# A change to a kernel

A Trainium2 kernel in raw Bass. Each change is traced through the code before it is run; then its result is given, and at the end why.

## The inputs

The reference program's inputs, by name, type and shape:

~~~text
x: float32 [4, 128, 128, 128]
L0_conv_ln0_g: float32 [128]
L0_conv_ln0_b: float32 [128]
L0_conv_ln1_g: float32 [128]
L0_conv_ln1_b: float32 [128]
L0_conv_ln2_g: float32 [128]
L0_conv_ln2_b: float32 [128]
L0_conv_W_out: float32 [128, 128]
L0_conv_W_whiten: float32 [128, 128]
L0_conv_W_key: float32 [512, 128]
L0_conv_W_recep: float32 [128, 128]
L0_conv_W_value: float32 [128, 512]
L0_ffn_router_w: float32 [128, 8]
L0_ffn_router_b: float32 [8]
L0_ffn_expert_w: float32 [8, 128, 128]
L0_ffn_expert_b: float32 [8, 128]
~~~

## The kernel

This version passes the check below. Parts that the changes do not touch are left out, as marked.

~~~python
from contextlib import ExitStack
import concourse.bass as bass
from concourse import mybir
P = 128
TILES = 4
TOKENS = TILES * P
SLOTS = 2
UNROLL = 4
ACT = mybir.ActivationFunctionType
ALU = mybir.AluOpType
F32 = mybir.dt.float32
F32R = mybir.dt.float32r
U32 = mybir.dt.uint32
EPS_CHANNEL = 1e-6
EPS = 1e-5
DEPTH = 7
FIRST_LOOPED = 9
X, T0, T1, X1 = range(4)
Y_TURN = 3
Z3_TURN, Z2_TURN = 0, 1
TANH_BLOCK = 2
SCALAR_CHUNK = 1
def metaformer_layer(
    nc: bass.Bass,
    x: bass.AP,
    ln0_g: bass.AP,
# ... lines 27 to 42 left out
):
    B, C, H, W = x.shape
    HID = w_key_t.shape[1]
    HB = HID // P
    E = router_w.shape[1]
    HALF = E // 2
    PER_IMAGE = H * W // TOKENS
    GROUPS = B * PER_IMAGE
    CHUNKS = 2 * TILES
    assert C == P and H * W % TOKENS == 0 and HALF * P == TOKENS and HB == 4 and E == 8
    ROUNDS = (GROUPS - 3 - FIRST_LOOPED) // UNROLL
# ... lines 54 to 57 left out
    with ExitStack() as ctx:
        def sb(name, shape, dt=F32):
            return ctx.enter_context(nc.sbuf_tensor(name, shape, dt))
        def sem(name):
            return ctx.enter_context(nc.semaphore(name))
        bank = [ctx.enter_context(nc.psum_tensor(f"bank{i}", [P, TOKENS], F32)) for i in range(8)]
        turn_a, turn_b, value, att = bank[0], bank[1], bank[2], bank[7]
        hidden = [bank[3], bank[4], bank[5], bank[6]]
        expert_means, rout_means = (bank[2], bank[6]), bank[7][:, 0:router_w.shape[1]]
        expert_ring = [bank[2], bank[7], bank[5], bank[6]]
        def tiled(t):
            return t[:].rearrange("p (t c) -> p t c", t=TILES)
        ident = sb("ident", [P, P])
# ... lines 71 to 74 left out
        expert_ids = sb("expert_ids", [P, 2, E])
# ... lines 76 to 78 left out
        g1_col, b1_col, g2_col, b2_col, b2_less_g2 = (cols[:, i:i + 1] for i in range(5))
# ... lines 80 to 83 left out
        exp_hi = sb("exp_hi", [P, E * C], F32R)
        exp_lo = sb("exp_lo", [P, E * C], F32R)
# ... lines 86 to 94 left out
        full = sb("full", [P, HID + C])
# ... lines 96 to 106 left out
        z1 = sb("z1", [P, TILES, C])
        silu = sb("silu", [P, TOKENS])
        t1 = sb("t1", [P, UNROLL, TILES, C])
        z2 = sb("z2", [P, TILES, C])
        z2_full = sb("z2_full", [P, TOKENS])
# ... lines 112 to 116 left out
        gated_kv = sb("gated_kv", [P, TOKENS])
        x1 = sb("x1", [P, UNROLL, TILES, C])
        z3 = sb("z3", [P, TILES, C])
        z3_hi = sb("z3_hi", [P, TOKENS], F32R)
        z3_lo = sb("z3_lo", [P, TOKENS], F32R)
# ... lines 122 to 125 left out
        top_id = sb("top_id", [P, TILES, 2])
        logit_gap = sb("logit_gap", [P, TILES])
        gap_tanh = sb("gap_tanh", [P, TILES])
        top_prob = sb("top_prob", [P, TILES, 2])
        one_hot = sb("one_hot", [P, TILES, 2, E])
        gates = sb("gates", [P, TILES, E])
        weighted = sb("weighted", [P, UNROLL, E, TOKENS])
        paced = sb("paced", [P, 2, UNROLL])
        y_out = sb("y_out", [P, SLOTS, TOKENS])
# ... lines 135 to 143 left out
        y_stored = [sem(f"y_stored{i}") for i in range(SLOTS)]
        x_turned, z1_turned, z2_turned, z3_turned = (sem(n) for n in ("x_turned", "z1_turned", "z2_turned", "z3_turned"))
        att_done, recep_done, value_done, router_done, y_turned = (
            sem(n) for n in ("att_done", "recep_done", "value_done", "router_done", "y_turned"))
        key_done = sem("key_done")
        experts_done = sem("experts_done")
        x_tok_ready, z1_ready, silu_ready, z2_ready, z2_hi_ready = (
            sem(n) for n in ("x_tok_ready", "z1_ready", "silu_ready", "z2_ready", "z2_hi_ready"))
        z2_full_ready = sem("z2_full_ready")
        relu_ready, squared_ready = sem("relu_ready"), sem("squared_ready")
        gate_ready, z3_ready, z3_hi_ready, gap_tanh_ready, y_ready = (
            sem(n) for n in ("gate_ready", "z3_ready", "z3_hi_ready", "gap_tanh_ready", "y_ready"))
        weighted_scalar_ready = sem("weighted_scalar_ready")
        bn_ready, var_eps_ready = sem("bn_ready"), sem("var_eps_ready")
        centred_ready, t0_ready, t1_ready, z2_lo_ready = (
            sem(n) for n in ("centred_ready", "t0_ready", "t1_ready", "z2_lo_ready"))
        gated_kv_ready, x1_ready, z3_lo_ready = (sem(n) for n in ("gated_kv_ready", "x1_ready", "z3_lo_ready"))
        logit_parts_ready, logits_ready = sem("logit_parts_ready"), sem("logits_ready")
        top_logit_ready, top_index_ready, logit_gap_ready, top_id_ready, top_prob_ready, one_hot_ready, one_hot_weighted, gates_ready = (
            sem(n) for n in ("top_logit_ready", "top_index_ready", "logit_gap_ready", "top_id_ready", "top_prob_ready",
                             "one_hot_ready", "one_hot_weighted", "gates_ready"))
        weighted_ready = sem("weighted_ready")
        rstd_t_ready, shift_t_ready = sem("rstd_t_ready"), sem("shift_t_ready")
        rstd_x1_ready, shift_x1_ready = sem("rstd_x1_ready"), sem("shift_x1_ready")
        carried_ready = sem("carried_ready")
        halves_added, quarters_added, experts_added = (
            sem(n) for n in ("halves_added", "quarters_added", "experts_added"))
        y_sum_ready = sem("y_sum_ready")
        def y_group(place):
            return swapped.get(place, place) if isinstance(place, int) else place
        def direct(g):
            return isinstance(g, int) and g >= GROUPS - 2
        def count(g, per=1, extra=0):
            return (g + 1) * per + extra
        def live(g):
            return 0 <= g < GROUPS if isinstance(g, int) else True
        def wait_for(eng, semaphore, g, per=1, extra=0):
            if live(g):
                eng.wait_ge(semaphore, count(g, per, extra))
# ... lines 183 to 190 left out
            else:
                eng.wait_ge(weighted_ready, count(g - 1, CHUNKS - 1, c + (c < SCALAR_CHUNK)))
        def statistics_rows(s):
            rows = [row for row, g in ((X, s + 1), (T0, s), (T1, s - 1), (X1, s - 3)) if live(g)]
            return (rows[0], rows[-1] + 1) if rows else None
        def run_steps(eng, step, prepare={}):
            for s in range(FIRST_LOOPED):
# ... lines 198 to 243 left out
        def _(pe):
# ... lines 245 to 281 left out
            def step(s, q):
# ... lines 283 to 289 left out
                if live(g):
                    wait_for(pe, squared_ready, g, HB)
                    if live(s - 5):
                        wait_weighted(pe, s - 5, 4)
                    else:
                        wait_for(pe, gated_kv_ready, s - 4)
                for t in range(TILES):
                    g = s - 3
                    if live(g):
# ... lines 299 to 303 left out
                    g = s - 4
                    if t == Z3_TURN and live(g):
                        wait_for(pe, z3_ready, g)
                        wait_for(pe, relu_ready, s - 3, HB)
                        turn(hidden[0], lambda t: z3[:, t, :], z3_turned)
                    g = s - 2
                    if t == Z2_TURN and live(g):
# ... lines 311 to 313 left out
                g = s - 4
                if live(g):
                    wait_for(pe, z3_lo_ready, g)
                    wait_for(pe, relu_ready, s - 3, HB)
                    for t in range(TILES):
                        tok, both_parts = slice(t * P, (t + 1) * P), hidden[1][:, t * 2 * E:(t + 1) * 2 * E]
                        pe.matmul(both_parts, z3_hi[:, tok], rout_parts[:], start=True, stop=False)
                        last = pe.matmul(both_parts[:, 0:E], z3_lo[:, tok], rout_parts[:, 0:E], start=False, stop=True)
                    last.then_inc(router_done, 1)
                g = s - 1
                if live(g):
                    wait_for(pe, z1_ready, g)
                    wait_first(pe, (weighted_ready, s - 5, CHUNKS - 1, 0), (relu_ready, s - 3, HB, 0))
                    turn(hidden[3], lambda t: z1[:, t, :], z1_turned)
                wait_for(pe, z2_lo_ready, s - 2)
                for j in range(HB):
                    g = s - 2
                    if live(g):
                        if j == 0:
                            wait_first(pe, (z3_lo_ready, s - 4, 1, 0), (relu_ready, s - 3, HB, 0))
                        elif j == 1:
                            wait_first(pe, (logit_parts_ready, s - 4, 1, 0), (relu_ready, s - 3, HB, 0))
                        elif j == 2 and live(s - 5):
                            wait_weighted(pe, s - 5, 6)
                        elif j == 3:
                            wait_first(pe, (silu_ready, s - 1, 1, 0), (relu_ready, s - 3, HB, 0))
                        cut = slice(j * P, (j + 1) * P)
                        split_product(hidden[j][:], mix_hi[:, cut], mix_lo[:, cut], z2_hi[:], z2_lo[:]).then_inc(key_done, 1)
                g = s - 1
                if live(g):
                    wait_for(pe, silu_ready, g)
                    if isinstance(g, int) and g == 0:
# ... lines 346 to 350 left out
                    for t in range(TILES):
                        last = pe.matmul(att[:, t * C:(t + 1) * C], silu[:, t * P:(t + 1) * P], wout[:], start=True, stop=True)
                    last.then_inc(att_done, 1)
                g = s - 2
                if live(g):
                    wait_for(pe, z2_full_ready, g)
                    for t in range(TILES):
                        tok = slice(t * P, (t + 1) * P)
                        last = pe.matmul(turn_a[:, t * C:(t + 1) * C], z2_full[:, tok], full[:, HID:], start=True, stop=True)
                    last.then_inc(recep_done, 1)
                for c in range(CHUNKS):
                    g = s - 4
                    if live(g):
                        t, h = divmod(c, 2)
                        if c == 0:
                            wait_first(pe, (gated_kv_ready, s - 3, 1, 0), (weighted_ready, g - 1, CHUNKS - 1, 0))
                        elif c == 1:
                            wait_first(pe, (t1_ready, s - 1, 1, 0), (weighted_ready, g - 1, CHUNKS - 1, 0))
                        elif c < 4:
                            wait_first(pe, (relu_ready, s - 2, HB, c + 1 - HB), (logits_ready, g, 1, 0))
                        else:
                            wait_weighted(pe, g, c - 4)
                        tok, cut = slice(t * P, (t + 1) * P), slice(h * TOKENS, (h + 1) * TOKENS)
                        split_product(expert_ring[c % 4][:], z3_hi[:, tok], z3_lo[:, tok], exp_hi[:, cut], exp_lo[:, cut]
                                      ).then_inc(experts_done, 1)
                    place = s - 7
                    g = y_group(place)
                    if c == Y_TURN and live(place):
                        if direct(g):
                            wait_weighted(pe, g, SCALAR_CHUNK)
                            wait_weighted(pe, g, CHUNKS - 1)
                            wait_for(pe, y_ready, place - 1)
                            turn_sum(turn_b, g % UNROLL, y_turned)
                        else:
                            wait_for(pe, y_sum_ready, g, 16)
                            wait_first(pe, (x_tok_ready, s + 1, 1, 0), (y_ready, place - 1, 1, 0))
                            slot = g % UNROLL if isinstance(g, int) else (q - 7) % UNROLL
                            turn(turn_b, lambda t: weighted[:, slot, 0, t * P:(t + 1) * P], y_turned)
            pe.wait_ge(ident_loaded, 16)
            pe.wait_ge(x_loaded[0], 16)
            turn(turn_b, lambda t: x_in[:, 0, t * P:(t + 1) * P], x_turned)
            run_steps(pe, step, {2: prepare_mix, 4: await_experts})
        @block.scalar
        def _(act):
            def normalise(dst, src, row, ready, tiles=range(TILES)):
                for t in tiles:
                    last = act.activation(dst[:, t, :], src[:, t, :], ACT.Identity,
                                          bias=shift[:, row, t:t + 1], scale=rstd[:, row, t:t + 1])
                if t == TILES - 1:
                    last.then_inc(ready, 1)
            def step(s, q):
                k = q % SLOTS
                g = s - 4
# ... lines 404 to 418 left out
                if live(g):
                    wait_for(act, z2_lo_ready, g)
                    act.activation(z2_full[:], turn_a[:], ACT.Identity, bias=1.0).then_inc(z2_full_ready, 1)
                g = s - 1
                if live(g):
                    wait_for(act, z1_turned, g)
                    wait_for(act, att_done, g - 1)
                    act.activation(silu[:], hidden[3][:], ACT.Silu, bias=b1_col, scale=g1_col).then_inc(silu_ready, 1)
                for j in range(HB + 1):
                    g = s - 2
                    if live(g):
                        if j < HB:
                            act.wait_ge(key_done, count(g - 1, HB, j + 1))
# ... lines 432 to 434 left out
                        if j > 0:
                            act.wait_ge(relu_ready, count(g - 1, HB, j))
                            act.activation(squared[:, j - 1, :], relu[:, j - 1, :], ACT.Square).then_inc(squared_ready, 1)
                    g = s - 4
                    if j == TANH_BLOCK and live(g):
                        wait_for(act, logit_gap_ready, g)
                        act.activation(gap_tanh[:], logit_gap[:], ACT.Tanh, scale=0.5).then_inc(gap_tanh_ready, 1)
                g = s - 2
                if live(g):
                    wait_for(act, recep_done, g)
                    wait_for(act, gated_kv_ready, g - 1)
                    act.activation(gate_tanh[:], turn_a[:], ACT.Tanh, scale=0.5).then_inc(gate_ready, 1)
                g = s - 4
                if live(g):
                    t, h = divmod(SCALAR_CHUNK, 2)
                    wait_for(act, gates_ready, g)
                    wait_for(act, y_turned, g - UNROLL)
                    act.wait_ge(experts_done, count(g - 1, CHUNKS, SCALAR_CHUNK + 1))
                    for e in range(HALF):
                        one = slice(e * C, (e + 1) * C)
                        last = act.activation(weighted[:, q, h * HALF + e, t * C:(t + 1) * C], expert_ring[SCALAR_CHUNK % 4][:, one], ACT.Copy,
                                              scale=gates[:, t, h * HALF + e:h * HALF + e + 1])
                    last.then_inc(weighted_scalar_ready, 1)
                g = s - 7
                if live(g):
                    wait_for(act, y_turned, g)
                    if live(g - 2):
                        act.wait_ge(y_stored[1 - k], load_count(g - 2, 1 - k))
                    act.activation(y_out[:, 1 - k, :], turn_b[:], ACT.Copy).then_inc(y_ready, 1)
                g = s - 3
                if live(g):
                    act.wait_ge(shift_x1_ready, count(g))
# ... lines 467 to 469 left out
                if live(g):
                    act.wait_ge(shift_t_ready, count(s))
                    wait_for(act, z2_turned, g - 1)
                    normalise(z2, t1[:, (q - 1) % UNROLL], T1, z2_ready, range(TILES // 2))
                g = s + 2
                if live(g):
                    wait_for(act, x_turned, g)
                    wait_for(act, carried_ready, g - UNROLL, 16)
                    act.activation(x_tok[:, (q + 2) % UNROLL], tiled(turn_b), ACT.Copy).then_inc(x_tok_ready, 1)
                g = s - 1
                if live(g):
                    normalise(z2, t1[:, (q - 1) % UNROLL], T1, z2_ready, range(TILES // 2, TILES))
            for g in range(2):
                act.wait_ge(x_turned, count(g))
                act.activation(x_tok[:, g], tiled(turn_b), ACT.Copy).then_inc(x_tok_ready, 1)
# ... lines 485 to 487 left out
        def _(dve):
# ... lines 489 to 528 left out
                    last = dve.bn_stats(bn[:, row, i, :], src[:, 2 * i:2 * i + 2, :].rearrange("p j c -> p c j"))
                return last
            moments = bn[:].rearrange("p r i (j f) -> p r (i j) f", j=2)
            def row_statistics(s, lo, hi):
                rows = slice(lo, hi)
                dve.wait_ge(bn_ready, count(s + 1))
                if not live(s - 1):
                    if live(s - 2):
                        dve.wait_ge(shift_t_ready, count(s - 1))
                    else:
                        wait_for(dve, shift_x1_ready, s - 4)
                dve.tensor_scalar(neg_mean[:, rows], moments[:, rows, :, 1], -1.0, None, ALU.mult)
                dve.scalar_tensor_tensor(var_eps[:, rows], moments[:, rows, :, 2], 1.0 / C, eps_rows[:, rows], ALU.mult, ALU.add
                                         ).then_inc(var_eps_ready, 1)
            def prepare_first():
                prepare_rows()
                wait_for(dve, x_tok_ready, 0)
                pair_statistics(x_tok[:, 0], X).then_inc(bn_ready, 1)
                row_statistics(-1, X, X + 1)
            def step(s, q):
                k = q % SLOTS
                if live(s):
# ... lines 551 to 575 left out
                        wait_for(dve, gate_ready, s - 3)
                    dve.scalar_tensor_tensor(gated_kv[:], gate_tanh[:], 1.0, value[:], ALU.add, ALU.mult
                                             ).then_inc(gated_kv_ready, 1)
                if live(s - 4):
                    parts = hidden[1][:, 0:TILES * 2 * E].rearrange("p (t e) -> p t e", t=TILES)
                    wait_for(dve, router_done, s - 4)
                    dve.tensor_copy(logit_parts[:], parts).then_inc(logit_parts_ready, 1)
# ... lines 583 to 590 left out
                        last = dve.max(top_logit[:, t, :], logits[:, t, :])
                    last.then_inc(top_logit_ready, 1)
                if live(s - 3):
                    dve.wait_ge(gated_kv_ready, count(s - 3))
                    wait_for(dve, carried_ready, s - 3, 16)
                    wait_for(dve, y_sum_ready, s - 7, 16)
                    dve.tensor_tensor(x1[:, (q - 3) % UNROLL], tiled(gated_kv), t1[:, (q - 3) % UNROLL], ALU.add).then_inc(x1_ready, 1)
                if live(s - 4):
                    dve.wait_ge(top_logit_ready, count(s - 4))
                    dve.tensor_tensor(logit_gap[:], top_logit[:, :, 1], top_logit[:, :, 0], ALU.subtract).then_inc(logit_gap_ready, 1)
                    for t in range(TILES):
                        last = dve.max_index(top_index[:, t, :], top_logit[:, t, :], logits[:, t, :])
                    last.then_inc(top_index_ready, 1)
                if live(s - 3):
                    dve.wait_ge(x1_ready, count(s - 3))
                    pair_statistics(x1[:, (q - 3) % UNROLL], X1, range(1))
                if live(s - 4):
                    dve.wait_ge(top_index_ready, count(s - 4))
                    dve.tensor_copy(top_id[:], top_index[:, :, 0:2]).then_inc(top_id_ready, 1)
                if live(s - 1):
                    wait_for(dve, att_done, s - 1)
                    dve.tensor_tensor(t1[:, (q - 1) % UNROLL], tiled(att), t0[:, 1 - k], ALU.add).then_inc(t1_ready, 1)
                if live(s - 3):
                    last_bn = pair_statistics(x1[:, (q - 3) % UNROLL], X1, range(1, TILES // 2))
                if live(s - 1):
                    dve.wait_ge(t1_ready, count(s - 1))
                    last_bn = pair_statistics(t1[:, (q - 1) % UNROLL], T1)
                rows = statistics_rows(s)
                if rows:
                    last_bn.then_inc(bn_ready, 1)
                if live(s - 4):
                    dve.wait_ge(top_id_ready, count(s - 4))
                    for j in range(2):
                        last = dve.tensor_tensor(one_hot[:, :, j, :], expert_ids[:, 0:1, :].to_broadcast([P, TILES, E]),
                                                 top_id[:, :, j:j + 1].to_broadcast([P, TILES, E]), ALU.is_equal)
                    last.then_inc(one_hot_ready, 1)
                if rows:
                    row_statistics(s, *rows)
                if live(s - 4):
                    wait_for(dve, gap_tanh_ready, s - 4)
                    dve.tensor_scalar(top_prob[:, :, 0], gap_tanh[:], -0.5, 0.5, ALU.mult, ALU.add)
                    dve.tensor_scalar(top_prob[:, :, 1], gap_tanh[:], 0.5, 0.5, ALU.mult, ALU.add).then_inc(top_prob_ready, 1)
                if live(s - 4):
                    dve.wait_ge(top_prob_ready, count(s - 4))
                    dve.wait_ge(one_hot_ready, count(s - 4))
                    dve.tensor_tensor(one_hot[:], one_hot[:], top_prob[:].unsqueeze(3).to_broadcast([P, TILES, 2, E]), ALU.mult
                                      ).then_inc(one_hot_weighted, 1)
                if live(s - 4):
                    dve.wait_ge(one_hot_weighted, count(s - 4))
                    dve.tensor_tensor(gates[:], one_hot[:, :, 0, :], one_hot[:, :, 1, :], ALU.add).then_inc(gates_ready, 1)
                g = s - 4
                if live(g):
                    dve.wait_ge(gates_ready, count(g))
                    for c in range(CHUNKS):
# ... lines 645 to 647 left out
                        if c == 0:
                            wait_for(dve, y_turned, g - UNROLL)
                        dve.wait_ge(experts_done, count(g - 1, CHUNKS, c + 1))
                        dve.tensor_tensor(weighted[:, q, h * HALF:(h + 1) * HALF, t * C:(t + 1) * C], tiled(expert_ring[c % 4]),
                                          gates[:, t, h * HALF:(h + 1) * HALF].unsqueeze(2).to_broadcast([P, HALF, C]), ALU.mult
                                          ).then_inc(weighted_ready, 1)
            run_steps(dve, step, {0: prepare_first, 2: prepare_mix, 3: prepare_experts})
        @block.gpsimd
        def _(pool):
# ... lines 657 to 664 left out
            def step(s, q):
                k = q % SLOTS
                def add_halves(slot, n, done):
                    pool.dma_start(weighted[:, slot, 0:n].rearrange("p e t -> p (e t)"),
                                   weighted[:, slot, n:2 * n].rearrange("p e t -> p (e t)"), accum_op=ALU.add).then_inc(done, 16)
                def add_tokens(dst, src, done):
                    pool.dma_start(dst, src, accum_op=ALU.add).then_inc(done, 16)
                sums, joins = live(s - 5) and not direct(s - 5), live(s - 7) and not direct(s - 7)
                if sums:
                    wait_weighted(pool, s - 5, SCALAR_CHUNK)
                    wait_weighted(pool, s - 5, CHUNKS - 1)
                if joins:
                    wait_for(pool, experts_added, s - 7, 16)
                if sums or joins:
                    pool.tensor_tensor(paced[:, 0, q:q + 1], minus_half[:, 0, 0:1], minus_half[:, 0, 0:1], ALU.add)
                if joins:
                    slot = (q - 7) % UNROLL
                    add_tokens(weighted[:, slot, 0], x1[:, slot].rearrange("p t c -> p (t c)"), y_sum_ready)
                if sums:
                    add_halves((q - 5) % UNROLL, 4, halves_added)
                if live(s - 2):
                    wait_for(pool, z2_ready, s - 2)
                if not direct(s - 6):
                    wait_for(pool, quarters_added, s - 6, 16)
                if live(s - 2) or live(s - 6):
                    pool.tensor_tensor(paced[:, 1, q:q + 1], minus_half[:, 0, 0:1], minus_half[:, 0, 0:1], ALU.add)
                if live(s - 2):
                    slot = (q - 2) % UNROLL
                    add_tokens(t1[:, slot].rearrange("p t c -> p (t c)"), x_tok[:, slot].rearrange("p t c -> p (t c)"), carried_ready)
                if live(s - 6) and not direct(s - 6):
                    add_halves((q - 6) % UNROLL, 1, experts_added)
                if statistics_rows(s):
                    pool.wait_ge(var_eps_ready, count(s + 1))
                if live(s - 3):
                    wait_for(pool, z3_ready, s - 4)
                    pool.tensor_tensor(rstd[:, X1], var_eps[:, X1], minus_half[:, 0], ALU.pow).then_inc(rstd_x1_ready, 1)
                    wait_for(pool, rstd_x1_ready, s - 3)
                    pool.tensor_tensor(shift[:, X1], neg_mean[:, X1], rstd[:, X1], ALU.mult).then_inc(shift_x1_ready, 1)
                if not direct(s - 5):
                    wait_for(pool, halves_added, s - 5, 16)
                if live(s) or live(s - 1):
                    lo, hi = (X if live(s + 1) else T0 if live(s) else T1), (T1 if live(s - 1) else T0) + 1
                    wait_for(pool, z1_ready, s - 1)
                    wait_for(pool, z2_ready, s - 2)
# ... lines 709 to 712 left out
                    pool.tensor_tensor(shift[:, rows], neg_mean[:, rows], rstd[:, rows], ALU.mult).then_inc(shift_t_ready, 1)
                if live(s - 5) and not direct(s - 5):
                    add_halves((q - 5) % UNROLL, 2, quarters_added)
            pool.wait_ge(var_eps_ready, 1)
            pool.tensor_tensor(rstd[:, X], var_eps[:, X], minus_half[:, 0], ALU.pow).then_inc(rstd_t_ready, 1)
            run_steps(pool, step)
ROW_LOADS, MIX_LOADS, EXPERT_LOADS = 3, 7, 5
def load_count(g, k):
    return (g // 2 + 1) * 16 if isinstance(g, int) else (g - k + 2) * 8
def kernel(**inputs):
# ... lines 723 to 742 left out
    args = [nc.dram_tensor(n, a.shape, mybir.dt.from_np(a.dtype), kind="ExternalInput").ap() for n, a in arrays.items()]
    args.append(nc.dram_tensor("out", arrays["in_x"].shape, F32, kind="ExternalOutput").ap())
# ... lines 745 to 748 left out
~~~

## The check

Each version is built for the chip and then run in the instruction-level simulator with its race detector on. The run must end, and the outputs must be finite and agree with the reference within bounds. A version can fail by a data race, a semaphore race, a deadlock, NaN or inf, wrong values, a read of memory that it has not written, or a refusal by the build. The simulator fills memory that was never written with NaN and refuses most reads of bytes that still belong to an earlier tile.

## Change 1, to the kernel above

~~~diff
--- before.py
+++ after.py
@@ -16,10 +16,9 @@
 DEPTH = 7
 FIRST_LOOPED = 9
 X, T0, T1, X1 = range(4)
-Y_TURN = 3
 Z3_TURN, Z2_TURN = 0, 1
-TANH_BLOCK = 2
 SCALAR_CHUNK = 1
+RING = 6
 def metaformer_layer(
     nc: bass.Bass,
     x: bass.AP,
@@ -64,7 +63,7 @@
         turn_a, turn_b, value, att = bank[0], bank[1], bank[2], bank[7]
         hidden = [bank[3], bank[4], bank[5], bank[6]]
         expert_means, rout_means = (bank[2], bank[6]), bank[7][:, 0:router_w.shape[1]]
-        expert_ring = [bank[2], bank[7], bank[5], bank[6]]
+        expert_ring = [*hidden, value, att]
         def tiled(t):
             return t[:].rearrange("p (t c) -> p t c", t=TILES)
         ident = sb("ident", [P, P])
@@ -155,6 +154,7 @@
             sem(n) for n in ("gate_ready", "z3_ready", "z3_hi_ready", "gap_tanh_ready", "y_ready"))
         weighted_scalar_ready = sem("weighted_scalar_ready")
         bn_ready, var_eps_ready = sem("bn_ready"), sem("var_eps_ready")
+        bn_x1_ready, var_x1_ready = sem("bn_x1_ready"), sem("var_x1_ready")
         centred_ready, t0_ready, t1_ready, z2_lo_ready = (
             sem(n) for n in ("centred_ready", "t0_ready", "t1_ready", "z2_lo_ready"))
         gated_kv_ready, x1_ready, z3_lo_ready = (sem(n) for n in ("gated_kv_ready", "x1_ready", "z3_lo_ready"))
@@ -191,7 +191,7 @@
             else:
                 eng.wait_ge(weighted_ready, count(g - 1, CHUNKS - 1, c + (c < SCALAR_CHUNK)))
         def statistics_rows(s):
-            rows = [row for row, g in ((X, s + 1), (T0, s), (T1, s - 1), (X1, s - 3)) if live(g)]
+            rows = [row for row, g in ((X, s + 1), (T0, s), (T1, s - 1)) if live(g)]
             return (rows[0], rows[-1] + 1) if rows else None
         def run_steps(eng, step, prepare={}):
             for s in range(FIRST_LOOPED):
@@ -291,8 +291,6 @@
                     wait_for(pe, squared_ready, g, HB)
                     if live(s - 5):
                         wait_weighted(pe, s - 5, 4)
-                    else:
-                        wait_for(pe, gated_kv_ready, s - 4)
                 for t in range(TILES):
                     g = s - 3
                     if live(g):
@@ -304,7 +302,10 @@
                     g = s - 4
                     if t == Z3_TURN and live(g):
                         wait_for(pe, z3_ready, g)
-                        wait_for(pe, relu_ready, s - 3, HB)
+                        if live(s - 5):
+                            wait_weighted(pe, s - 5, 6)
+                        else:
+                            wait_for(pe, relu_ready, s - 3, HB)
                         turn(hidden[0], lambda t: z3[:, t, :], z3_turned)
                     g = s - 2
                     if t == Z2_TURN and live(g):
@@ -314,17 +315,15 @@
                 g = s - 4
                 if live(g):
                     wait_for(pe, z3_lo_ready, g)
-                    wait_for(pe, relu_ready, s - 3, HB)
+                    if live(s - 5):
+                        wait_weighted(pe, s - 5, 7)
+                    else:
+                        wait_for(pe, relu_ready, s - 3, HB)
                     for t in range(TILES):
                         tok, both_parts = slice(t * P, (t + 1) * P), hidden[1][:, t * 2 * E:(t + 1) * 2 * E]
                         pe.matmul(both_parts, z3_hi[:, tok], rout_parts[:], start=True, stop=False)
                         last = pe.matmul(both_parts[:, 0:E], z3_lo[:, tok], rout_parts[:, 0:E], start=False, stop=True)
                     last.then_inc(router_done, 1)
-                g = s - 1
-                if live(g):
-                    wait_for(pe, z1_ready, g)
-                    wait_first(pe, (weighted_ready, s - 5, CHUNKS - 1, 0), (relu_ready, s - 3, HB, 0))
-                    turn(hidden[3], lambda t: z1[:, t, :], z1_turned)
                 wait_for(pe, z2_lo_ready, s - 2)
                 for j in range(HB):
                     g = s - 2
@@ -333,12 +332,37 @@
                             wait_first(pe, (z3_lo_ready, s - 4, 1, 0), (relu_ready, s - 3, HB, 0))
                         elif j == 1:
                             wait_first(pe, (logit_parts_ready, s - 4, 1, 0), (relu_ready, s - 3, HB, 0))
-                        elif j == 2 and live(s - 5):
-                            wait_weighted(pe, s - 5, 6)
-                        elif j == 3:
-                            wait_first(pe, (silu_ready, s - 1, 1, 0), (relu_ready, s - 3, HB, 0))
+                        elif live(s - 5):
+                            wait_weighted(pe, s - 5, j)
+                        else:
+                            wait_for(pe, relu_ready, s - 3, HB)
                         cut = slice(j * P, (j + 1) * P)
                         split_product(hidden[j][:], mix_hi[:, cut], mix_lo[:, cut], z2_hi[:], z2_lo[:]).then_inc(key_done, 1)
+                g = s - 1
+                if live(g):
+                    wait_for(pe, z1_ready, g)
+                    wait_for(pe, gated_kv_ready, s - 3)
+                    turn(value, lambda t: z1[:, t, :], z1_turned)
+                g = s - 2
+                if live(g):
+                    wait_for(pe, z2_full_ready, g)
+                    for t in range(TILES):
+                        tok = slice(t * P, (t + 1) * P)
+                        last = pe.matmul(turn_a[:, t * C:(t + 1) * C], z2_full[:, tok], full[:, HID:], start=True, stop=True)
+                    last.then_inc(recep_done, 1)
+                place = s - 7
+                g = y_group(place)
+                if live(place):
+                    if direct(g):
+                        wait_weighted(pe, g, SCALAR_CHUNK)
+                        wait_weighted(pe, g, CHUNKS - 1)
+                        wait_for(pe, y_ready, place - 1)
+                        turn_sum(turn_b, g % UNROLL, y_turned)
+                    else:
+                        wait_for(pe, y_sum_ready, g, 16)
+                        wait_first(pe, (x_tok_ready, s + 1, 1, 0), (y_ready, place - 1, 1, 0))
+                        slot = g % UNROLL if isinstance(g, int) else (q - 7) % UNROLL
+                        turn(turn_b, lambda t: weighted[:, slot, 0, t * P:(t + 1) * P], y_turned)
                 g = s - 1
                 if live(g):
                     wait_for(pe, silu_ready, g)
@@ -351,53 +375,34 @@
                     for t in range(TILES):
                         last = pe.matmul(att[:, t * C:(t + 1) * C], silu[:, t * P:(t + 1) * P], wout[:], start=True, stop=True)
                     last.then_inc(att_done, 1)
-                g = s - 2
-                if live(g):
-                    wait_for(pe, z2_full_ready, g)
-                    for t in range(TILES):
-                        tok = slice(t * P, (t + 1) * P)
-                        last = pe.matmul(turn_a[:, t * C:(t + 1) * C], z2_full[:, tok], full[:, HID:], start=True, stop=True)
-                    last.then_inc(recep_done, 1)
-                for c in range(CHUNKS):
-                    g = s - 4
-                    if live(g):
+                g = s - 4
+                if live(g):
+                    for c in range(CHUNKS):
                         t, h = divmod(c, 2)
-                        if c == 0:
-                            wait_first(pe, (gated_kv_ready, s - 3, 1, 0), (weighted_ready, g - 1, CHUNKS - 1, 0))
-                        elif c == 1:
+                        if c == 1:
+                            wait_first(pe, (relu_ready, s - 2, HB, c + 1 - HB), (logit_parts_ready, g, 1, 0))
+                        elif c < HB and live(s - 2):
+                            wait_for(pe, relu_ready, s - 2, HB, c + 1 - HB)
+                        elif c == 4:
+                            wait_first(pe, (silu_ready, s - 1, 1, 0), (gated_kv_ready, s - 3, 1, 0), (weighted_ready, g - 1, CHUNKS - 1, 0))
+                        elif c == 5:
                             wait_first(pe, (t1_ready, s - 1, 1, 0), (weighted_ready, g - 1, CHUNKS - 1, 0))
-                        elif c < 4:
-                            wait_first(pe, (relu_ready, s - 2, HB, c + 1 - HB), (logits_ready, g, 1, 0))
-                        else:
-                            wait_weighted(pe, g, c - 4)
+                        elif c >= RING:
+                            wait_weighted(pe, g, c - RING)
                         tok, cut = slice(t * P, (t + 1) * P), slice(h * TOKENS, (h + 1) * TOKENS)
-                        split_product(expert_ring[c % 4][:], z3_hi[:, tok], z3_lo[:, tok], exp_hi[:, cut], exp_lo[:, cut]
+                        split_product(expert_ring[c % RING][:], z3_hi[:, tok], z3_lo[:, tok], exp_hi[:, cut], exp_lo[:, cut]
                                       ).then_inc(experts_done, 1)
-                    place = s - 7
-                    g = y_group(place)
-                    if c == Y_TURN and live(place):
-                        if direct(g):
-                            wait_weighted(pe, g, SCALAR_CHUNK)
-                            wait_weighted(pe, g, CHUNKS - 1)
-                            wait_for(pe, y_ready, place - 1)
-                            turn_sum(turn_b, g % UNROLL, y_turned)
-                        else:
-                            wait_for(pe, y_sum_ready, g, 16)
-                            wait_first(pe, (x_tok_ready, s + 1, 1, 0), (y_ready, place - 1, 1, 0))
-                            slot = g % UNROLL if isinstance(g, int) else (q - 7) % UNROLL
-                            turn(turn_b, lambda t: weighted[:, slot, 0, t * P:(t + 1) * P], y_turned)
             pe.wait_ge(ident_loaded, 16)
             pe.wait_ge(x_loaded[0], 16)
             turn(turn_b, lambda t: x_in[:, 0, t * P:(t + 1) * P], x_turned)
             run_steps(pe, step, {2: prepare_mix, 4: await_experts})
         @block.scalar
         def _(act):
-            def normalise(dst, src, row, ready, tiles=range(TILES)):
-                for t in tiles:
+            def normalise(dst, src, row, ready):
+                for t in range(TILES):
                     last = act.activation(dst[:, t, :], src[:, t, :], ACT.Identity,
                                           bias=shift[:, row, t:t + 1], scale=rstd[:, row, t:t + 1])
-                if t == TILES - 1:
-                    last.then_inc(ready, 1)
+                last.then_inc(ready, 1)
             def step(s, q):
                 k = q % SLOTS
                 g = s - 4
@@ -419,12 +424,16 @@
                 if live(g):
                     wait_for(act, z2_lo_ready, g)
                     act.activation(z2_full[:], turn_a[:], ACT.Identity, bias=1.0).then_inc(z2_full_ready, 1)
-                g = s - 1
-                if live(g):
-                    wait_for(act, z1_turned, g)
-                    wait_for(act, att_done, g - 1)
-                    act.activation(silu[:], hidden[3][:], ACT.Silu, bias=b1_col, scale=g1_col).then_inc(silu_ready, 1)
                 for j in range(HB + 1):
+                    g = s - 1
+                    if j == HB - 1 and live(g):
+                        wait_for(act, z1_turned, g)
+                        wait_for(act, att_done, g - 1)
+                        act.activation(silu[:], value[:], ACT.Silu, bias=b1_col, scale=g1_col).then_inc(silu_ready, 1)
+                    g = s - 4
+                    if j == HB - 1 and live(g):
+                        wait_for(act, logit_gap_ready, g)
+                        act.activation(gap_tanh[:], logit_gap[:], ACT.Tanh, scale=0.5).then_inc(gap_tanh_ready, 1)
                     g = s - 2
                     if live(g):
                         if j < HB:
@@ -435,15 +444,17 @@
                         if j > 0:
                             act.wait_ge(relu_ready, count(g - 1, HB, j))
                             act.activation(squared[:, j - 1, :], relu[:, j - 1, :], ACT.Square).then_inc(squared_ready, 1)
-                    g = s - 4
-                    if j == TANH_BLOCK and live(g):
-                        wait_for(act, logit_gap_ready, g)
-                        act.activation(gap_tanh[:], logit_gap[:], ACT.Tanh, scale=0.5).then_inc(gap_tanh_ready, 1)
                 g = s - 2
                 if live(g):
                     wait_for(act, recep_done, g)
                     wait_for(act, gated_kv_ready, g - 1)
                     act.activation(gate_tanh[:], turn_a[:], ACT.Tanh, scale=0.5).then_inc(gate_ready, 1)
+                g = s - 7
+                if live(g):
+                    wait_for(act, y_turned, g)
+                    if live(g - 2):
+                        act.wait_ge(y_stored[1 - k], load_count(g - 2, 1 - k))
+                    act.activation(y_out[:, 1 - k, :], turn_b[:], ACT.Copy).then_inc(y_ready, 1)
                 g = s - 4
                 if live(g):
                     t, h = divmod(SCALAR_CHUNK, 2)
@@ -452,15 +463,9 @@
                     act.wait_ge(experts_done, count(g - 1, CHUNKS, SCALAR_CHUNK + 1))
                     for e in range(HALF):
                         one = slice(e * C, (e + 1) * C)
-                        last = act.activation(weighted[:, q, h * HALF + e, t * C:(t + 1) * C], expert_ring[SCALAR_CHUNK % 4][:, one], ACT.Copy,
+                        last = act.activation(weighted[:, q, h * HALF + e, t * C:(t + 1) * C], expert_ring[SCALAR_CHUNK % RING][:, one], ACT.Copy,
                                               scale=gates[:, t, h * HALF + e:h * HALF + e + 1])
                     last.then_inc(weighted_scalar_ready, 1)
-                g = s - 7
-                if live(g):
-                    wait_for(act, y_turned, g)
-                    if live(g - 2):
-                        act.wait_ge(y_stored[1 - k], load_count(g - 2, 1 - k))
-                    act.activation(y_out[:, 1 - k, :], turn_b[:], ACT.Copy).then_inc(y_ready, 1)
                 g = s - 3
                 if live(g):
                     act.wait_ge(shift_x1_ready, count(g))
@@ -470,15 +475,12 @@
                 if live(g):
                     act.wait_ge(shift_t_ready, count(s))
                     wait_for(act, z2_turned, g - 1)
-                    normalise(z2, t1[:, (q - 1) % UNROLL], T1, z2_ready, range(TILES // 2))
+                    normalise(z2, t1[:, (q - 1) % UNROLL], T1, z2_ready)
                 g = s + 2
                 if live(g):
                     wait_for(act, x_turned, g)
                     wait_for(act, carried_ready, g - UNROLL, 16)
                     act.activation(x_tok[:, (q + 2) % UNROLL], tiled(turn_b), ACT.Copy).then_inc(x_tok_ready, 1)
-                g = s - 1
-                if live(g):
-                    normalise(z2, t1[:, (q - 1) % UNROLL], T1, z2_ready, range(TILES // 2, TILES))
             for g in range(2):
                 act.wait_ge(x_turned, count(g))
                 act.activation(x_tok[:, g], tiled(turn_b), ACT.Copy).then_inc(x_tok_ready, 1)
@@ -529,22 +531,16 @@
                     last = dve.bn_stats(bn[:, row, i, :], src[:, 2 * i:2 * i + 2, :].rearrange("p j c -> p c j"))
                 return last
             moments = bn[:].rearrange("p r i (j f) -> p r (i j) f", j=2)
-            def row_statistics(s, lo, hi):
-                rows = slice(lo, hi)
-                dve.wait_ge(bn_ready, count(s + 1))
-                if not live(s - 1):
-                    if live(s - 2):
-                        dve.wait_ge(shift_t_ready, count(s - 1))
-                    else:
-                        wait_for(dve, shift_x1_ready, s - 4)
+            def moments_to_rows(rows, done):
                 dve.tensor_scalar(neg_mean[:, rows], moments[:, rows, :, 1], -1.0, None, ALU.mult)
                 dve.scalar_tensor_tensor(var_eps[:, rows], moments[:, rows, :, 2], 1.0 / C, eps_rows[:, rows], ALU.mult, ALU.add
-                                         ).then_inc(var_eps_ready, 1)
+                                         ).then_inc(done, 1)
             def prepare_first():
                 prepare_rows()
                 wait_for(dve, x_tok_ready, 0)
                 pair_statistics(x_tok[:, 0], X).then_inc(bn_ready, 1)
-                row_statistics(-1, X, X + 1)
+                dve.wait_ge(bn_ready, 1)
+                moments_to_rows(slice(X, X + 1), var_eps_ready)
             def step(s, q):
                 k = q % SLOTS
                 if live(s):
@@ -576,6 +572,11 @@
                         wait_for(dve, gate_ready, s - 3)
                     dve.scalar_tensor_tensor(gated_kv[:], gate_tanh[:], 1.0, value[:], ALU.add, ALU.mult
                                              ).then_inc(gated_kv_ready, 1)
+                if live(s - 3):
+                    dve.wait_ge(gated_kv_ready, count(s - 3))
+                    wait_for(dve, carried_ready, s - 3, 16)
+                    wait_for(dve, y_sum_ready, s - 7, 16)
+                    dve.tensor_tensor(x1[:, (q - 3) % UNROLL], tiled(gated_kv), t1[:, (q - 3) % UNROLL], ALU.add).then_inc(x1_ready, 1)
                 if live(s - 4):
                     parts = hidden[1][:, 0:TILES * 2 * E].rearrange("p (t e) -> p t e", t=TILES)
                     wait_for(dve, router_done, s - 4)
@@ -591,27 +592,40 @@
                         last = dve.max(top_logit[:, t, :], logits[:, t, :])
                     last.then_inc(top_logit_ready, 1)
                 if live(s - 3):
-                    dve.wait_ge(gated_kv_ready, count(s - 3))
-                    wait_for(dve, carried_ready, s - 3, 16)
-                    wait_for(dve, y_sum_ready, s - 7, 16)
-                    dve.tensor_tensor(x1[:, (q - 3) % UNROLL], tiled(gated_kv), t1[:, (q - 3) % UNROLL], ALU.add).then_inc(x1_ready, 1)
+                    dve.wait_ge(x1_ready, count(s - 3))
+                    pair_statistics(x1[:, (q - 3) % UNROLL], X1, range(1))
                 if live(s - 4):
                     dve.wait_ge(top_logit_ready, count(s - 4))
                     dve.tensor_tensor(logit_gap[:], top_logit[:, :, 1], top_logit[:, :, 0], ALU.subtract).then_inc(logit_gap_ready, 1)
+                if live(s - 3):
+                    pair_statistics(x1[:, (q - 3) % UNROLL], X1, range(1, TILES // 2)).then_inc(bn_x1_ready, 1)
+                if live(s - 4):
                     for t in range(TILES):
                         last = dve.max_index(top_index[:, t, :], top_logit[:, t, :], logits[:, t, :])
                     last.then_inc(top_index_ready, 1)
                 if live(s - 3):
-                    dve.wait_ge(x1_ready, count(s - 3))
-                    pair_statistics(x1[:, (q - 3) % UNROLL], X1, range(1))
+                    dve.wait_ge(bn_x1_ready, count(s - 3))
+                    wait_for(dve, shift_x1_ready, s - 4)
+                    moments_to_rows(slice(X1, X1 + 1), var_x1_ready)
                 if live(s - 4):
                     dve.wait_ge(top_index_ready, count(s - 4))
                     dve.tensor_copy(top_id[:], top_index[:, :, 0:2]).then_inc(top_id_ready, 1)
+                    wait_for(dve, gap_tanh_ready, s - 4)
+                    dve.tensor_scalar(top_prob[:, :, 0], gap_tanh[:], -0.5, 0.5, ALU.mult, ALU.add)
+                    dve.tensor_scalar(top_prob[:, :, 1], gap_tanh[:], 0.5, 0.5, ALU.mult, ALU.add).then_inc(top_prob_ready, 1)
+                    dve.wait_ge(top_id_ready, count(s - 4))
+                    for j in range(2):
+                        last = dve.tensor_tensor(one_hot[:, :, j, :], expert_ids[:, 0:1, :].to_broadcast([P, TILES, E]),
+                                                 top_id[:, :, j:j + 1].to_broadcast([P, TILES, E]), ALU.is_equal)
+                    last.then_inc(one_hot_ready, 1)
                 if live(s - 1):
                     wait_for(dve, att_done, s - 1)
                     dve.tensor_tensor(t1[:, (q - 1) % UNROLL], tiled(att), t0[:, 1 - k], ALU.add).then_inc(t1_ready, 1)
-                if live(s - 3):
-                    last_bn = pair_statistics(x1[:, (q - 3) % UNROLL], X1, range(1, TILES // 2))
+                if live(s - 4):
+                    dve.wait_ge(top_prob_ready, count(s - 4))
+                    dve.wait_ge(one_hot_ready, count(s - 4))
+                    dve.tensor_tensor(one_hot[:], one_hot[:], top_prob[:].unsqueeze(3).to_broadcast([P, TILES, 2, E]), ALU.mult
+                                      ).then_inc(one_hot_weighted, 1)
                 if live(s - 1):
                     dve.wait_ge(t1_ready, count(s - 1))
                     last_bn = pair_statistics(t1[:, (q - 1) % UNROLL], T1)
@@ -619,25 +633,13 @@
                 if rows:
                     last_bn.then_inc(bn_ready, 1)
                 if live(s - 4):
-                    dve.wait_ge(top_id_ready, count(s - 4))
-                    for j in range(2):
-                        last = dve.tensor_tensor(one_hot[:, :, j, :], expert_ids[:, 0:1, :].to_broadcast([P, TILES, E]),
-                                                 top_id[:, :, j:j + 1].to_broadcast([P, TILES, E]), ALU.is_equal)
-                    last.then_inc(one_hot_ready, 1)
-                if rows:
-                    row_statistics(s, *rows)
-                if live(s - 4):
-                    wait_for(dve, gap_tanh_ready, s - 4)
-                    dve.tensor_scalar(top_prob[:, :, 0], gap_tanh[:], -0.5, 0.5, ALU.mult, ALU.add)
-                    dve.tensor_scalar(top_prob[:, :, 1], gap_tanh[:], 0.5, 0.5, ALU.mult, ALU.add).then_inc(top_prob_ready, 1)
-                if live(s - 4):
-                    dve.wait_ge(top_prob_ready, count(s - 4))
-                    dve.wait_ge(one_hot_ready, count(s - 4))
-                    dve.tensor_tensor(one_hot[:], one_hot[:], top_prob[:].unsqueeze(3).to_broadcast([P, TILES, 2, E]), ALU.mult
-                                      ).then_inc(one_hot_weighted, 1)
-                if live(s - 4):
                     dve.wait_ge(one_hot_weighted, count(s - 4))
                     dve.tensor_tensor(gates[:], one_hot[:, :, 0, :], one_hot[:, :, 1, :], ALU.add).then_inc(gates_ready, 1)
+                if rows:
+                    dve.wait_ge(bn_ready, count(s + 1))
+                    if not isinstance(s, int) or s > 0:
+                        dve.wait_ge(shift_t_ready, count(s - 1))
+                    moments_to_rows(slice(*rows), var_eps_ready)
                 g = s - 4
                 if live(g):
                     dve.wait_ge(gates_ready, count(g))
@@ -648,7 +650,7 @@
                         if c == 0:
                             wait_for(dve, y_turned, g - UNROLL)
                         dve.wait_ge(experts_done, count(g - 1, CHUNKS, c + 1))
-                        dve.tensor_tensor(weighted[:, q, h * HALF:(h + 1) * HALF, t * C:(t + 1) * C], tiled(expert_ring[c % 4]),
+                        dve.tensor_tensor(weighted[:, q, h * HALF:(h + 1) * HALF, t * C:(t + 1) * C], tiled(expert_ring[c % RING]),
                                           gates[:, t, h * HALF:(h + 1) * HALF].unsqueeze(2).to_broadcast([P, HALF, C]), ALU.mult
                                           ).then_inc(weighted_ready, 1)
             run_steps(dve, step, {0: prepare_first, 2: prepare_mix, 3: prepare_experts})
@@ -669,18 +671,10 @@
                                    weighted[:, slot, n:2 * n].rearrange("p e t -> p (e t)"), accum_op=ALU.add).then_inc(done, 16)
                 def add_tokens(dst, src, done):
                     pool.dma_start(dst, src, accum_op=ALU.add).then_inc(done, 16)
-                sums, joins = live(s - 5) and not direct(s - 5), live(s - 7) and not direct(s - 7)
-                if sums:
+                if live(s - 5) and not direct(s - 5):
                     wait_weighted(pool, s - 5, SCALAR_CHUNK)
                     wait_weighted(pool, s - 5, CHUNKS - 1)
-                if joins:
-                    wait_for(pool, experts_added, s - 7, 16)
-                if sums or joins:
                     pool.tensor_tensor(paced[:, 0, q:q + 1], minus_half[:, 0, 0:1], minus_half[:, 0, 0:1], ALU.add)
-                if joins:
-                    slot = (q - 7) % UNROLL
-                    add_tokens(weighted[:, slot, 0], x1[:, slot].rearrange("p t c -> p (t c)"), y_sum_ready)
-                if sums:
                     add_halves((q - 5) % UNROLL, 4, halves_added)
                 if live(s - 2):
                     wait_for(pool, z2_ready, s - 2)
@@ -693,15 +687,18 @@
                     add_tokens(t1[:, slot].rearrange("p t c -> p (t c)"), x_tok[:, slot].rearrange("p t c -> p (t c)"), carried_ready)
                 if live(s - 6) and not direct(s - 6):
                     add_halves((q - 6) % UNROLL, 1, experts_added)
-                if statistics_rows(s):
-                    pool.wait_ge(var_eps_ready, count(s + 1))
                 if live(s - 3):
+                    wait_for(pool, var_x1_ready, s - 3)
                     wait_for(pool, z3_ready, s - 4)
                     pool.tensor_tensor(rstd[:, X1], var_eps[:, X1], minus_half[:, 0], ALU.pow).then_inc(rstd_x1_ready, 1)
                     wait_for(pool, rstd_x1_ready, s - 3)
                     pool.tensor_tensor(shift[:, X1], neg_mean[:, X1], rstd[:, X1], ALU.mult).then_inc(shift_x1_ready, 1)
+                if statistics_rows(s):
+                    pool.wait_ge(var_eps_ready, count(s + 1))
                 if not direct(s - 5):
                     wait_for(pool, halves_added, s - 5, 16)
+                if not direct(s - 6):
+                    wait_for(pool, experts_added, s - 6, 16)
                 if live(s) or live(s - 1):
                     lo, hi = (X if live(s + 1) else T0 if live(s) else T1), (T1 if live(s - 1) else T0) + 1
                     wait_for(pool, z1_ready, s - 1)
@@ -713,6 +710,9 @@
                     pool.tensor_tensor(shift[:, rows], neg_mean[:, rows], rstd[:, rows], ALU.mult).then_inc(shift_t_ready, 1)
                 if live(s - 5) and not direct(s - 5):
                     add_halves((q - 5) % UNROLL, 2, quarters_added)
+                if live(s - 6) and not direct(s - 6):
+                    slot = (q - 6) % UNROLL
+                    add_tokens(weighted[:, slot, 0], x1[:, slot].rearrange("p t c -> p (t c)"), y_sum_ready)
             pool.wait_ge(var_eps_ready, 1)
             pool.tensor_tensor(rstd[:, X], var_eps[:, X], minus_half[:, 0], ALU.pow).then_inc(rstd_t_ready, 1)
             run_steps(pool, step)
~~~

### Trace

1. The hunks in order.
- Constants: `Y_TURN` and `TANH_BLOCK` go, `RING = 6` comes.
- `expert_ring` becomes banks 3, 4, 5, 6, 2, 7.
- New semaphores `bn_x1_ready` and `var_x1_ready`; `statistics_rows` loses X1.
- PE: the `gated_kv_ready, s - 4` wait goes; z3 turn and router wait on chunks 6 and 7; the z1 turn moves from bank 6 to bank 2, after the keys; recep and the y turn move before att; expert waits are rewritten.
- ACT: silu reads `value`; silu and gap_tanh move to j == 3; the y copy moves up; z2 is normalised in one piece.
- DVE: x1 moves before the logits; X1 moments get their own path; gates precede the T rows.
- Pool: X1 `pow` precedes the `var_eps_ready` wait; the x1 join moves from step s (group s-7) to the end of step s (group s-6).

2. Ring map. Chunks 0..7 go to banks 3, 4, 5, 6, 2, 7, 3, 4. ACT's chunk 1 reads `expert_ring[SCALAR_CHUNK % RING]`, bank 4, and DVE reads `c % RING`, so all three engines agree. `wait_weighted` has a DVE branch `count(g - 1, CHUNKS - 1, c + (c < SCALAR_CHUNK))`: chunk 0 gives 7g+1, chunk 2 gives 7g+2, chunk 7 gives 7g+7. Its first branch is partly left out.

3. Banks 3 and 4 in a middle step, s = 20. The z3 turn (group 16) writes bank 3 after weighted chunk 6 of group 15, its last reader. The router writes bank 4 after chunk 7 of group 15. Could ACT still be reading chunk 1 there? PE issued chunk 7 only after `wait_weighted(pe, g, c - RING)`, chunk 1, so ACT's read is over. Key 0 waits `z3_lo_ready` 16, key 1 `logit_parts_ready` 16. Chunk c < 4 of group 16 then waits relu of group 18 at 4*18+c+1, which is exactly that block's read.

4. Banks 5 and 6. Keys 2 and 3 wait on weighted chunks 2 and 3 of s-5. At s = 4 group -1 is dead and relu of group 1 is awaited instead. At the tail, s = GROUPS+2, `live(s - 2)` is false, so chunks 0, 2 and 3 take no wait. What protects them? For chunk 0, the router already waited `z3_lo_ready` for bank 3. For chunks 2 and 3, the router's wait for chunk 7 of s-5 covers the earlier DVE multiplies on that in-order queue, and relu of s-3 was awaited by the preceding step's chunks. Chunk 1 falls through to `logit_parts_ready`. These tail trips hold.

5. Bank 2 now carries value, z1 turn and chunk 4. Value of s-3 waits chunk 4 of s-5. With s-5 dead (s = 3, 4), the previous contents are z1, whose reader silu was awaited by PE through `silu_ready` before att in the step before; gated_kv of s-4 was awaited by that step's `wait_for(pe, gated_kv_ready, s - 3)`. The removed wait is therefore replaced. The z1 turn waits gated_kv of s-3, the read of value. Chunk 4 waits silu s-1, else gated_kv s-3, else the previous group's chunks.

6. Startup of bank 2: `expert_means = (bank[2], bank[6])`, and z1 turns now write bank 2 at steps 1 and 2. The producing and consuming lines for the means are left out. What is printed: the passing code wrote bank 6, the sibling, in those same steps with no live wait. The new bank 2 write comes later in the step, behind `z2_lo_ready` from step 2. Nothing printed shows bank 2 held longer, but this stays a small unseen remainder.

7. Bank 7: att's guard is in left-out lines. Previously chunks 1 and 5 were there, now only 5, so the last reader in the group is the same chunk. Chunk 5 waits `t1_ready` of s-1, and DVE issues t1 before its weighted loop.

8. Do the moved blocks close a wait cycle? ACT at j = 3 waits `z1_turned`; PE turns z1 after keys 0..3, needing `z1_ready` (earlier in ACT's same step) and gated_kv s-3 (DVE, after value, already issued). gap_tanh waits logit_gap; DVE reaches it after router results and x1. DVE then waits gap_tanh, and later att_done, for which PE needs silu, earlier on ACT. gate_tanh needs recep, which needs z2_full, issued before the j loop. The y copy needs y_turned, issued before the experts, so ACT reaches chunk 1 and PE's chunk 7 is released. No cycle.

9. turn_a and turn_b. Recep overwrites turn_a behind `z2_full_ready` and the earlier `z2_lo_ready`. The y turn waits `x_tok_ready` s+1, made at the end of ACT step s-1, or `y_ready`. The direct case waits all of g's chunks; it formerly stood after chunk 3 of the step's own group, so it could not have needed that group then either.

10. Statistics. `bn_x1_ready` rises once per live(s-3) and is waited at s-2. Overwriting `var_eps`/`neg_mean` X1 waits `shift_x1_ready` s-4, the pool's last use. `var_eps_ready` starts at 1 and rises for steps 0..GROUPS, so the pool's count(s+1) = s+2 agrees; `statistics_rows` is empty after GROUPS. DVE's T wait `count(s - 1)` = s matches one shift increment per pool step. At s = 0 no wait is needed there: X of group 0 is the only earlier row, and its pool pow precedes step 0's `rstd_t_ready`; the DVE line consuming that is left out.

11. The moved join. It follows `wait_for(pool, experts_added, s - 6, 16)`, and x1 of s-6 is known complete from `var_x1_ready` waited in pool step s-3. DVE overwrites that x1 slot in step s+1 after y_sum s-6. Weighted slots are reused only after `y_turned`.

12. Could two `y_sum_ready` DMAs overlap? In the middle, `var_x1_ready` of the next step follows DVE's y_sum wait. At the tail, the joins of GROUPS-4 and GROUPS-3 (steps GROUPS+2, GROUPS+3) have between them the issue and wait of experts_added GROUPS-3, on the same queue. The Trainium skill says DMAs sharing a semaphore can fill one another's count and that queue order does not order writes. In the earlier code join GROUPS-4 was likewise followed by that same DMA issue and wait before join GROUPS-3, so the order here is unchanged.

13. Small operands. gap_tanh is rewritten only after logit_gap, which follows DVE's use of the old value; gates are rewritten after gap_tanh, which ACT issues after the previous group's chunk 1. The three-option `wait_first` rests on a left-out signature.

14. Weighing: no certain fault appears. Remaining doubts are the startup means in bank 2, the tail semaphore and `wait_first`. The riskiest new access is the z1 turn into `value`, closed by `wait_for(pe, gated_kv_ready, s - 3)`, with the next value write closed through `silu_ready` and chunk 4. The forecast is a pass.

Verdict before the run: it passes the check (chance of passing: 82 in 100).

### Result

The version failed with a semaphore race.

~~~text
SemaphoreRace: Pool (I-5051) increments semaphore 171:carried_ready from 16 to 32 and is not ordered after Activation (I-2429)'s wait for it >= 16, which can be met by Pool (I-5041) (incremented it to 16) and also by this update: on hardware the wait may pass after either.
~~~

## Trying a fix

Pool's `carried_ready` DMA for group 1 raises the count from 16 to 32; ACT waits for 16, group 0. ACT step 2 waits through `wait_for(act, carried_ready, g - UNROLL, 16)`. Pool step 3 issues group 1 behind `z2_ready` of group 1. Formerly that increment followed ACT's wait, because z2's second half was normalised after `x_tok`. The single `normalise` call now raises it before the wait, and `quarters_added` gives no wait this early. The update is ordered after neither wait nor first increment. DVE's wait for x1 is exposed too. A repair can order each carried DMA behind its predecessor's completion; a Pool wait covers both readers and keeps z2 whole. The moved join gets a like wait on `y_sum_ready`.

~~~diff
--- before.py
+++ after.py
@@ -679,4 +679,5 @@
                 if live(s - 2):
                     wait_for(pool, z2_ready, s - 2)
+                    wait_for(pool, carried_ready, s - 3, 16)
                 if not direct(s - 6):
                     wait_for(pool, quarters_added, s - 6, 16)
@@ -700,4 +701,5 @@
                 if not direct(s - 6):
                     wait_for(pool, experts_added, s - 6, 16)
+                    wait_for(pool, y_sum_ready, s - 7, 16)
                 if live(s) or live(s - 1):
                     lo, hi = (X if live(s + 1) else T0 if live(s) else T1), (T1 if live(s - 1) else T0) + 1
~~~

Each carried DMA now follows the full count of the one before, so every wait's counted increments precede the next update. The join does the same. Both awaited DMAs were issued one Pool step earlier and need nothing later, so no cycle arises; `live` skips dead groups, and direct groups never reach the new join wait. The remaining risk is a second fault that the race hid, chiefly around left-out lines such as the startup means in bank 2. Chance of passing: 80 in 100.

The patched version passed the check.

The run confirms that the `carried_ready` race is gone and that nothing behind it fails the check; the patched version was not run on a chip. The Pool wait before the carried DMA cures the fault and gives up the overlap of two carries. The `y_sum_ready` wait was added for the tail that trace step 12 doubted; its need is not proven.

## Why change 1 failed

By the checker's rule, an uncounted increment must follow the wait or the increments that it counted. Before the change, z2's second half stood below ACT's carried wait and alone raised `z2_ready`, which Pool awaits. A chip would be exposed too (not run): the Trainium skill's DMA page says two DMAs in flight on one semaphore can fill each other's count. ACT could overwrite x_tok slot 0 while carry 0 reads it.

The trace in hindsight. No step visited the fault. Step 1 notes "z2 is normalised in one piece" and nothing after it asks what the split's second half did besides compute. Comparing ACT's step before and after shows it: the removed `range(TILES // 2, TILES)` call stood below `wait_for(act, carried_ready, g - UNROLL, 16)`. Running step 2 on ACT against step 3 on Pool would have shown carry 1 released early.

Step 11 examined the moved join but left out the carry, another accumulating DMA in the same Pool step.

Step 12 asked the right question of `y_sum_ready` only, and then leaned on the earlier code having the same order. That was a doubt rather than a named fault.

Step 14 found no certain fault, forecast a pass, and ranked the wrong access as riskiest.

To carry over. When a change moves the instruction that raises a semaphore above a wait on the same engine, list every consumer of that semaphore and check whether it relied on that wait having passed, above all before it issues another DMA on the semaphore waited for.
